# A change to a kernel

A Trainium2 kernel in Tile for eight cores. Each change is traced through the code before it is run; then its result is given, and at the end why.

## The inputs

From the reference program:

~~~python
kernel_name = 'mk_macaron_d1_jaxref_r2_359466'
~~~

The reference program's inputs, by name, type and shape, before any split over the cores:

~~~text
L0_attn_x: bfloat16 [8, 2048, 512]
L0_attn_Wa: bfloat16 [512, 512]
L0_attn_Wx: bfloat16 [512, 512]
L0_attn_ba: bfloat16 [512]
L0_attn_bx: bfloat16 [512]
L0_attn_Lam: bfloat16 [512]
L0_ffn_Wq: bfloat16 [512, 512]
L0_ffn_routers: bfloat16 [255, 512]
L0_ffn_leaf_keys: bfloat16 [256, 512]
L0_ffn_leaf_values: bfloat16 [256, 512]
L0_ffn_Wout_w: bfloat16 [512, 512]
L0_ffn_Wout_b: bfloat16 [512]
~~~

## The kernel

This version passes the check below.

~~~python
import math
import ml_dtypes
import numpy as np
import concourse.bass as bass
import concourse.tile as tile
from concourse import mybir
from concourse.libnrt import (
    PhysicalAddress,
    get_dma_mask_from_physical,
    logical_to_physical_core_id,
)
dt = mybir.dt
A = mybir.AluOpType
F = mybir.ActivationFunctionType
BF, FH, F32, I32 = dt.bfloat16, dt.float16, dt.float32, dt.int32
T = 2048
D = 512
EPS = 1e-5
LN8 = math.log(8.0)
CHUNKS = [256, 512, 512, 512, 256]
LAT = 0.2
def input_shard_spec():
    return {"L0_attn_x": (("core_a", "core_b", "hbm"), None, None)}
def _bitrev(v, bits):
    r = 0
    for _ in range(bits):
        r = (r << 1) | (v & 1)
        v >>= 1
    return r
def _tables():
    pa = np.zeros((128, 128), np.float32)
    pb = np.zeros((128, 128), np.float32)
    for l in range(7):
        for p in range(2**l):
            pa[2**l - 1 + _bitrev(p, l), 2**l + p] = 1.0
    for p in range(128):
        pb[_bitrev(p, 7), p] = 1.0
    p8 = np.zeros((256, 256), np.float32)
    s = 2.0**-9
    for p in range(128):
        left, right = _bitrev(p, 8), _bitrev(p + 128, 8)
        p8[left, p] = s
        p8[right, p] = s
        p8[right, 128 + p] = s
        p8[left, 128 + p] = -s
    ident = np.eye(128, dtype=np.float32)
    tab = np.concatenate([ident, pa, pb, p8[:128], p8[128:]], axis=1)
    return tab.astype(ml_dtypes.bfloat16)
class Buf:
    def __init__(self, pool, tag, shape, dtype, cap, tile_=None):
        self.pool, self.tag, self.shape, self.dtype, self.cap = pool, tag, shape, dtype, cap
        self.t = tile_
        self.users = 0
        self.placed = tile_ is not None
    def __getitem__(self, ix):
        if self.t is None:
            self.t = self.pool.tile(list(self.shape), self.dtype, name=self.tag, tag=self.tag, bufs=self.cap)
        return self.t[ix]
class Plan:
    def __init__(self):
        self.ops = []
        self.w, self.r = {}, {}
    def op(self, engs, fn, r=(), w=(), table=None, bias=0.0):
        o = dict(i=len(self.ops), engs=engs, fn=fn, table=table, bias=bias, deps=set(), succ=[])
        def norm(items):
            return [(it, None) if isinstance(it, Buf) else it for it in items]
        def over(d, b, part):
            m = d.get(id(b), {})
            return [e for p, e in m.items() if part is None or p is None or p == part]
        r, w = norm(r), norm(w)
        for b, p in r:
            for e in over(self.w, b, p):
                o["deps"].update(e)
        for b, p in w:
            for e in over(self.w, b, p) + over(self.r, b, p):
                o["deps"].update(e)
        for b, p in r:
            self.r.setdefault(id(b), {}).setdefault(p, set()).add(o["i"])
        for b, p in w:
            if p is None:
                self.r[id(b)] = {}
                self.w[id(b)] = {None: {o["i"]}}
            else:
                self.r.get(id(b), {}).pop(p, None)
                self.w.setdefault(id(b), {})[p] = {o["i"]}
        o["deps"].discard(o["i"])
        o["bufs"] = list({id(b): b for b, _ in r + w}.values())
        for b in o["bufs"]:
            b.users += 1
        self.ops.append(o)
        return o
    def schedule(self):
        ops = self.ops
        for o in ops:
            for d in o["deps"]:
                ops[d]["succ"].append(o["i"])
        for o in reversed(ops):
            c = min(o["engs"].values())
            o["prio"] = c + LAT + max([ops[j]["prio"] for j in o["succ"]], default=0.0)
        for o in ops:
            o["key"] = -(o["prio"] + o["bias"])
        nd = {o["i"]: len(o["deps"]) for o in ops}
        ready_at = {o["i"]: 0.0 for o in ops}
        cand = {o["i"] for o in ops if nd[o["i"]] == 0}
        engines = {e for o in ops for e in o["engs"]}
        free = {e: 0.0 for e in engines}
        used, freed_at = {}, {}
        left = {}
        table = "gen"
        order = []
        t = 0.0
        pending = []
        def backlog(a, o):
            return sum(
                ops[j]["engs"][a]
                for j in cand
                if j != o["i"] and a in ops[j]["engs"] and ready_at[j] <= t + 0.5 and (len(ops[j]["engs"]) == 1 or ops[j]["key"] < o["key"])
            )
        while cand:
            pending.sort(key=lambda z: z[0])
            while pending and pending[0][0] <= t + 1e-9:
                _, tag = pending.pop(0)
                used[tag] -= 1
            did = False
            for e in sorted(engines, key=lambda z: free[z]):
                if free[e] > t + 1e-9:
                    continue
                best = None
                for i in sorted(cand, key=lambda j: (ops[j]["key"], j)):
                    o = ops[i]
                    if e not in o["engs"] or ready_at[i] > t + 1e-9:
                        continue
                    need = {}
                    for b in o["bufs"]:
                        if not b.placed:
                            need[(b.tag, b.cap)] = need.get((b.tag, b.cap), 0) + 1
                    if any(used.get(tg, 0) + n > cap for (tg, cap), n in need.items()):
                        continue
                    c = o["engs"][e]
                    if any(max(free[a], t) + backlog(a, o) + ca + 0.3 < t + c for a, ca in o["engs"].items() if a != e):
                        continue
                    best = o
                    break
                if best is None:
                    continue
                o = best
                did = True
                c = o["engs"][e]
                if e == "A" and o["table"] and o["table"] != table:
                    c += 1.3
                    table = o["table"]
                for b in o["bufs"]:
                    if not b.placed:
                        b.placed = True
                        used[b.tag] = used.get(b.tag, 0) + 1
                        left[id(b)] = b.users
                end = t + c
                free[e] = end
                order.append((o, e, t, end))
                cand.discard(o["i"])
                for b in o["bufs"]:
                    if id(b) in left:
                        left[id(b)] -= 1
                        if left[id(b)] == 0:
                            pending.append((max(end, freed_at.get(id(b), 0)) + LAT, b.tag))
                        freed_at[id(b)] = max(end, freed_at.get(id(b), 0))
                for j in o["succ"]:
                    nd[j] -= 1
                    ready_at[j] = max(ready_at[j], end + LAT)
                    if nd[j] == 0:
                        cand.add(j)
            if not did:
                nxt = [ready_at[i] for i in cand if ready_at[i] > t + 1e-9]
                nxt += [f for f in free.values() if f > t + 1e-9] + [p[0] for p in pending if p[0] > t + 1e-9]
                if not nxt:
                    raise RuntimeError(f"plan stuck at {t}: {[(ops[i]['engs'], [b.tag for b in ops[i]['bufs']]) for i in cand]}")
                t = min(nxt)
        assert len(order) == len(ops)
        self.span = max(z[3] for z in order)
        return order
def kernel(tc, ins, outs):
    nc = tc.nc
    eng = {"V": nc.vector, "A": nc.scalar, "P": nc.gpsimd, "T": nc.tensor, "S": nc.sync}
    PE, S = nc.tensor, nc.scalar
    x = ins["L0_attn_x"]
    out = outs[0]
    table = nc.inline_tensor(_tables(), name="own_tables")
    nch = len(CHUNKS)
    starts = [sum(CHUNKS[:k]) for k in range(nch)]
    recv = nc.dram_tensor("own_recv", [7, T, D], BF)
    pl = Plan()
    op = pl.op
    def v2(n):
        return 0.07 + n * 0.00053
    def v4(n):
        return 0.07 + n * 0.00027
    def v1(n):
        return 0.07 + n * 0.00105
    def ap(n):
        return (n + 61) / 1200.0 + 0.02
    def asb(n):
        return (n + 112) / 1200.0 + 0.02
    def pt2(n):
        return 0.1 + n * 0.002
    def pts(n):
        return 0.2 + n * 0.00083
    def mm_(n, cnt=1):
        return cnt * max(0.027, n / 2000.0)
    with (
        tc.sbuf_pool(name="const", bufs=1) as cp,
        tc.sbuf_pool(name="work", bufs=1) as wp,
        tc.psum_pool(name="ps", bufs=1) as pp,
    ):
        def const(name, shape, d):
            return Buf(cp, name, shape, d, 1, cp.tile(list(shape), d, name=name))
        tab = const("tab", [128, 896], BF)
        identh = const("identh", [128, 128], FH)
        GT = const("GT", [128, 4, 256], BF)
        GTc = const("GTc", [128, 4, 256], BF)
        Wa = const("Wa", [128, 4, D], BF)
        Wx = const("Wx", [128, 4, D], BF)
        M = const("M", [128, 2, D], BF)
        Mc = const("Mc", [128, 2, D], BF)
        rm = const("rm", [128, 2], FH)
        onesd = const("onesd", [128, 1], BF)
        brow = const("brow", [1, D], BF)
        krow = const("krow", [1, 128], BF)
        vec = const("vec", [128, 3, 4], BF)
        hba = const("hba", [128, 4], F32)
        hbx = const("hbx", [128, 4], F32)
        cexp = const("cexp", [128, 4], F32)
        quarter = const("quarter", [128, 1], F32)
        ident = tab[:, 0:128]
        def big(tag, cap, d=BF):
            return Buf(wp, tag, [128, 4, 512], d, cap)
        def sm(tag, n, cap, d=F32):
            return Buf(wp, tag, [128, n], d, cap)
        def ps(d=F32, n=512):
            return Buf(pp, "ps", [128, n], d, 8)
        xs = []
        for k in range(nch):
            xs.append(Buf(wp, "x%d" % k, None, BF, 1, wp.tile([128, CHUNKS[k] // 128, 512], BF, name="x%d" % k)))
        Wq = Buf(wp, "tr", None, BF, 3, wp.tile([128, 4, 512], BF, name="Wq"))
        rt = Buf(wp, "ti", None, BF, 3, wp.tile([128, 4, 512], BF, name="rt"))
        Wo = Buf(wp, "at", None, BF, 3, wp.tile([128, 4, 512], BF, name="Wo"))
        def ld(q, done, buf, part, dst, src):
            eng[q].dma_start(out=dst, in_=src)
            op({"D%d" % len(pl.ops): done}, lambda e: None, w=[(buf, part) if part is not None else buf])
        def ldx(q, done, k):
            C, s0 = CHUNKS[k], starts[k]
            ld(q, done, xs[k], None, xs[k][:, :, :], x[0, s0 : s0 + C, :].rearrange("(j p) d -> p j d", p=128))
        ld("S", 2.5, rt, "r0", rt[0:127, 0, :], ins["L0_ffn_routers"][0:127, :])
        ld("A", 2.5, tab, None, tab[:, :], table[:, :])
        ld("S", 3.0, rt, "r1", rt[:, 1, :], ins["L0_ffn_routers"][127:255, :])
        ldx("A", 3.5, 0)
        ld("S", 5.0, Wq, None, Wq[:, :, :], ins["L0_ffn_Wq"].rearrange("(b p) d -> p b d", p=128))
        ld("A", 6.0, rt, "lv", rt[:, 2:4, :], ins["L0_ffn_leaf_values"].rearrange("(b p) d -> p b d", p=128))
        ld("S", 7.0, Wo, None, Wo[:, :, :], ins["L0_ffn_Wout_w"].rearrange("(b p) d -> p b d", p=128))
        with nc.allow_non_contiguous_dma("small vectors"):
            for i, nm in enumerate(("L0_attn_ba", "L0_attn_bx", "L0_attn_Lam")):
                ld("P", 9.0, vec, i, vec[:, i, :], ins[nm].rearrange("(b p) -> p b", p=128))
        ld("P", 9.0, brow, None, brow[:, :], ins["L0_ffn_Wout_b"].rearrange("(o d) -> o d", o=1))
        ldx("S", 9.0, 1)
        ld("A", 10.0, Wa, None, Wa[:, :, :], ins["L0_attn_Wa"].rearrange("(b p) d -> p b d", p=128))
        ld("A", 11.5, Wx, None, Wx[:, :, :], ins["L0_attn_Wx"].rearrange("(b p) d -> p b d", p=128))
        for k in range(2, nch):
            ldx("S", 11.5 + 1.5 * (k - 1), k)
        op({"V": 0.3}, lambda e: (e.memset(krow[:, :], 2.0**-8), e.memset(onesd[:, :], 1.0 / D), e.memset(quarter[:, :], 0.25)), w=[krow, onesd, quarter])
        def copy(e, dst, src):
            if e is S:
                e.copy(dst, src)
            else:
                e.tensor_copy(dst, src)
        op({"V": 0.11}, lambda e: e.tensor_copy(identh[:, :], ident), r=[tab], w=[identh])
        wmv = sm("wmv", 8, 1)
        wst = sm("wst", 24, 1)
        wnb = Buf(wp, "wnb", [128, 4], BF, 1)
        rT = Buf(wp, "t", [128, 4, 256], BF, 3)
        for b in range(4):
            p_ = ps()
            def f(e, b=b, p_=p_):
                e.matmul(p_[:, 0:128], lhsT=rt[0:127, 0, b * 128 : (b + 1) * 128], rhs=tab[0:127, 128:256], start=True, stop=True)
                e.matmul(p_[:, 128:256], lhsT=rt[:, 1, b * 128 : (b + 1) * 128], rhs=tab[:, 256:384], start=True, stop=True)
            op({"T": mm_(128, 4)}, f, r=[(rt, "r0"), (rt, "r1"), tab], w=[p_], bias=50)
            op({"A": ap(256), "V": v1(256)}, lambda e, b=b, p_=p_: copy(e, rT[:, b, :], p_[:, 0:256]), r=[p_], w=[(rT, b)], bias=50)
        for b in range(4):
            def f(e, b=b):
                e.bn_stats(wst[:, b * 6 : b * 6 + 6], Wq[:, b, :])
                e.bn_aggr(wmv[:, 2 * b : 2 * b + 2], wst[:, b * 6 : b * 6 + 6])
            op({"V": 0.7}, f, r=[Wq], w=[(wst, b), (wmv, b)])
        op({"V": 0.07}, lambda e: e.tensor_scalar(wnb[:, :], wmv[:, 0:8].rearrange("p (b t) -> p b t", t=2)[:, :, 0], -1.0, None, A.mult), r=[wmv], w=[wnb])
        for b in range(4):
            p_ = ps()
            def f(e, b=b, p_=p_):
                for q in range(4):
                    e.matmul(p_[:, 0:256], lhsT=Wq[:, q, b * 128 : (b + 1) * 128], rhs=rT[:, q, :], start=(q == 0), stop=(q == 3))
            op({"T": mm_(256, 6)}, f, r=[Wq, rT], w=[p_], bias=50)
            op({"A": ap(256), "V": v1(256)}, lambda e, b=b, p_=p_: copy(e, GT[:, b, :], p_[:, 0:256]), r=[p_], w=[(GT, b)], bias=50)
        for b in range(4):
            p_ = ps()
            def f(e, b=b, p_=p_):
                for q in range(4):
                    e.matmul(p_[:, 0:256], lhsT=Wq[:, q, b * 128 : (b + 1) * 128], rhs=rT[:, q, :], start=(q == 0), stop=False)
                for q in range(4):
                    e.matmul(p_[:, 0:256], lhsT=wnb[:, q : q + 1].broadcast_to([128, 128]), rhs=rT[:, q, :], start=False, stop=(q == 3))
            op({"T": mm_(256, 8)}, f, r=[Wq, rT, wnb], w=[p_])
            op({"A": ap(256), "V": v1(256)}, lambda e, b=b, p_=p_: copy(e, GTc[:, b, :], p_[:, 0:256]), r=[p_], w=[(GTc, b)])
        op({"V": 0.1}, lambda e: e.memset(GTc[:, :, 0:1], 1.0 / D), w=[GTc])
        lvT = Buf(wp, "t", [128, 4, 256], BF, 3)
        for b in range(4):
            p_ = ps()
            def f(e, b=b, p_=p_):
                for h in range(2):
                    e.matmul(p_[:, 0:256], lhsT=rt[:, 2 + h, b * 128 : (b + 1) * 128], rhs=tab[:, 384 + h * 256 : 640 + h * 256], start=(h == 0), stop=(h == 1))
            op({"T": mm_(256, 3)}, f, r=[(rt, "lv"), tab], w=[p_])
            op({"A": ap(256), "V": v1(256)}, lambda e, b=b, p_=p_: copy(e, lvT[:, b, :], p_[:, 0:256]), r=[p_], w=[(lvT, b)])
        WoT = big("s", 3)
        for h in range(2):
            p_ = ps(BF, 1024)
            def f(e, h=h, p_=p_):
                for bb in range(2):
                    for o in range(4):
                        b = 2 * h + bb
                        e.transpose(p_[:, bb * 512 + o * 128 : bb * 512 + (o + 1) * 128], Wo[:, o, b * 128 : (b + 1) * 128], ident)
            op({"T": mm_(128, 8)}, f, r=[Wo, tab], w=[p_])
            op({"V": 0.6, "A": ap(1024)}, lambda e, h=h, p_=p_: copy(e, WoT[:, 2 * h : 2 * h + 2, :], p_[:, :].rearrange("p (b c) -> p b c", b=2)), r=[p_], w=[(WoT, h)])
        mst = sm("mst", 12, 1)
        mmv = sm("mmv", 4, 1)
        for h in range(2):
            p_ = ps()
            def f(e, h=h, p_=p_):
                for b in range(4):
                    e.matmul(p_[:, :], lhsT=lvT[:, b, h * 128 : (h + 1) * 128], rhs=WoT[:, b, :], start=(b == 0), stop=(b == 3 and h == 1))
                if h == 0:
                    e.matmul(p_[:, :], lhsT=krow[:, :], rhs=brow[:, :], start=False, stop=True)
            op({"T": mm_(512, 5)}, f, r=[lvT, WoT, krow, brow], w=[p_])
            def g(e, h=h, p_=p_):
                e.bn_stats(mst[:, 6 * h : 6 * h + 6], p_[:, :])
                e.bn_aggr(mmv[:, 2 * h : 2 * h + 2], mst[:, 6 * h : 6 * h + 6])
            op({"V": 0.75}, g, r=[p_], w=[(mst, h), (mmv, h)])
            op({"A": ap(512)}, lambda e, h=h, p_=p_: e.copy(M[:, h, :], p_[:, :]), r=[p_], w=[(M, h)])
            op({"V": 0.65}, lambda e, h=h, p_=p_: e.tensor_scalar(Mc[:, h, :], p_[:, :], mmv[:, 2 * h : 2 * h + 1], None, A.subtract), r=[p_, (mmv, h)], w=[(Mc, h)])
        op({"V": 0.07}, lambda e: e.tensor_copy(rm[:, :], mmv[:, 0:4].rearrange("p (b t) -> p b t", t=2)[:, :, 0]), r=[mmv], w=[rm])
        l1, l2 = sm("l1", 4, 1), sm("l2", 4, 1)
        def f(e):
            e.tensor_scalar(hba[:, :], vec[:, 0, :], 0.5, None, A.mult)
            e.tensor_scalar(hbx[:, :], vec[:, 1, :], 0.5, None, A.mult)
            e.tensor_scalar(l2[:, :], vec[:, 2, :], 0.0, -0.5 * LN8, A.min, A.add)
        op({"V": 0.21}, f, r=[vec], w=[hba, hbx, l2])
        def f(e):
            e.activation(l1[:, :], vec[:, 2, :], F.Abs)
            e.activation(l1[:, :], l1[:, :], F.Exp, scale=-1.0)
            e.activation(l1[:, :], l1[:, :], F.Ln, bias=1.0)
        op({"A": 3.5}, f, r=[vec], w=[l1], bias=-20)
        op({"V": 0.07}, lambda e: e.tensor_tensor(cexp[:, :], l2[:, :], l1[:, :], A.subtract), r=[l1, l2], w=[cexp])
        def rsqrt(v, n, tag):
            h = sm(tag + "h", 4, 2, I32)
            y = sm(tag + "y", 4, 2)
            a = sm(tag + "a", 4, 2)
            c = {"V": 0.08}
            op(c, lambda e: e.tensor_scalar(h[:, :n], v[:, :n].bitcast(I32), 1, None, A.logical_shift_right), r=[v], w=[h])
            op(c, lambda e: e.tensor_scalar(y[:, :n].bitcast(I32), h[:, :n], -1.0, float(0x5F3759DF), A.mult, A.add), r=[h], w=[y])
            for _ in range(2):
                op(c, lambda e: e.scalar_tensor_tensor(a[:, :n], y[:, :n], -0.5, y[:, :n], A.mult, A.mult), r=[y], w=[a])
                op(c, lambda e: e.tensor_tensor(a[:, :n], a[:, :n], v[:, :n], A.mult), r=[a, v], w=[a])
                op(c, lambda e: e.scalar_tensor_tensor(y[:, :n], a[:, :n], 1.5, y[:, :n], A.add, A.mult), r=[a, y], w=[y])
            return y
        def stage_ln1(k):
            nj = CHUNKS[k] // 128
            xt = xs[k]
            st = sm("bst", 24, 2)
            mv = sm("mv", 8, nch)
            nm = sm("nm", 4, 2)
            for j in range(nj):
                def f(e, j=j):
                    e.bn_stats(st[:, 6 * j : 6 * j + 6], xt[:, j, :])
                    e.bn_aggr(mv[:, 2 * j : 2 * j + 2], st[:, 6 * j : 6 * j + 6])
                    e.tensor_scalar(nm[:, j : j + 1], mv[:, 2 * j : 2 * j + 1], -1.0, None, A.mult)
                op({"V": 0.77}, f, r=[(xt, j)], w=[(st, j), (mv, j), (nm, j)])
                def g(e, j=j):
                    if e is S:
                        e.activation(xt[:, j, :], xt[:, j, :], F.Identity, bias=nm[:, j : j + 1])
                    else:
                        e.tensor_scalar(xt[:, j, :], xt[:, j, :], mv[:, 2 * j : 2 * j + 1], None, A.subtract)
                op({"V": 0.26, "A": asb(512) + 0.09}, g, r=[(mv, j), (nm, j), (xt, j)], w=[(xt, j)])
            v = sm("v1", 4, 2)
            op({"V": 0.08}, lambda e: e.tensor_scalar(v[:, :nj], mv[:, : 2 * nj].rearrange("p (b t) -> p b t", t=2)[:, :, 1], 1.0, EPS, A.mult, A.add), r=[mv], w=[v])
            y = rsqrt(v, nj, "r1")
            hr = sm("hr1", 4, 3)
            op({"V": 0.08}, lambda e: e.tensor_scalar(hr[:, :nj], y[:, :nj], 0.5, None, A.mult), r=[y], w=[hr])
            xcT = big("xcT", 3)
            for h in range((nj + 1) // 2):
                w = min(2, nj - h * 2)
                p_ = ps(BF, 1024)
                def f(e, h=h, w=w, p_=p_):
                    for jj in range(w):
                        for b in range(4):
                            e.transpose(p_[:, b * 256 + jj * 128 : b * 256 + (jj + 1) * 128], xt[:, 2 * h + jj, b * 128 : (b + 1) * 128], ident)
                op({"T": mm_(128, 4 * w)}, f, r=[(xt, 2 * h + jj) for jj in range(w)] + [tab], w=[p_])
                def g(e, h=h, w=w, p_=p_):
                    copy(e, xcT[:, :, h * 256 : h * 256 + w * 128], p_[:, :].rearrange("p (b c) -> p b c", b=4)[:, :, : w * 128])
                op({"V": 0.07 + w * 0.27, "A": ap(512 * w)}, g, r=[p_], w=[(xcT, h)])
            return dict(mv=mv, hr=hr, xcT=xcT)
        def gate_z(k, xT, G, parts):
            nj = CHUNKS[k] // 128
            zs = []
            for h in range((nj + 1) // 2):
                z = ps()
                zs.append(z)
                w = min(2, nj - 2 * h)
                def f(e, h=h, w=w, z=z):
                    for jj in range(w):
                        j = 2 * h + jj
                        for b in range(4):
                            e.matmul(z[:, jj * 256 : (jj + 1) * 256], lhsT=xT[:, b, j * 128 : (j + 1) * 128], rhs=G[:, b, :], start=(b == 0), stop=(b == 3))
                op({"T": mm_(256, 4 * w)}, f, r=[(xT, h) if parts else xT, G], w=[z])
            return zs
        def tree(k, zs, hr):
            C = CHUNKS[k]
            nj = C // 128
            t = Buf(wp, "t", [128, 4, 256], FH, 3)
            f_ = Buf(wp, "f", [128, 4, 2, 128], FH, 3)
            U = Buf(wp, "U", [128, 4, 256], FH, 3)
            ua = Buf(wp, "ua", [128, 4, 64], FH, 2)
            ub = Buf(wp, "ub", [128, 4, 64], FH, 2)
            for j in range(nj):
                op({"A": ap(256) + 0.09}, lambda e, j=j: e.activation(t[:, j, :], zs[j // 2][:, (j % 2) * 256 : (j % 2 + 1) * 256], F.Tanh, scale=hr[:, j : j + 1]), r=[zs[j // 2], hr], w=[(t, j)], table="gen")
            for i, sg in ((0, -1.0), (1, 1.0)):
                op({"P": pts(nj * 128), "V": v4(nj * 128)}, lambda e, i=i, sg=sg: e.tensor_scalar(f_[:, :nj, i, :], t[:, :nj, 0:128], sg, 1.0, A.mult, A.add), r=[t], w=[(f_, i)])
            cur = f_
            for l in range(1, 7):
                n = 2**l
                dst = U if l == 6 else (ua if l % 2 else ub)
                def g(e, n=n, dst=dst, cur=cur):
                    c = f_[:, :nj, :, 1] if cur is f_ else cur[:, :nj, 0:n]
                    e.tensor_tensor(
                        dst[:, :nj, 0 : 2 * n].rearrange("p j (s n) -> p j s n", s=2),
                        c.unsqueeze(2).broadcast_to([128, nj, 2, n]),
                        f_[:, :nj, :, n : 2 * n],
                        A.mult,
                    )
                op({"V": v2(nj * 2 * n)}, g, r=[cur if cur is f_ else (cur, "a"), f_], w=[(dst, "a")])
                cur = dst
            op({"V": v2(nj * 128)}, lambda e: e.tensor_tensor(U[:, :nj, 128:256], U[:, :nj, 0:128], t[:, :nj, 128:256], A.mult), r=[(U, "a"), t], w=[(U, "b")])
            UT = Buf(wp, "UT", [128, 2, 512], FH, 3)
            p_ = ps(FH, 1024)
            for h in range(2):
                def g(e, h=h):
                    for j in range(nj):
                        e.transpose(p_[:, h * 512 + j * 128 : h * 512 + (j + 1) * 128], U[:, j, h * 128 : (h + 1) * 128], identh[:, :])
                op({"T": mm_(128, nj)}, g, r=[(U, "ab"[h]), identh], w=[(p_, h)])
            op({"A": ap(2 * C), "V": 0.07 + 2 * C * 0.00053}, lambda e: copy(e, UT[:, :, :C], p_[:, :].rearrange("p (h c) -> p h c", h=2)[:, :, :C]), r=[p_], w=[UT])
            return UT
        def squares(k, src, tagcap):
            C = CHUNKS[k]
            nj = C // 128
            sq = big("sq", tagcap)
            def fn(e, b):
                if e is S:
                    e.activation(sq[:, b, :C], src[:, b, :C], F.Square)
                else:
                    e.tensor_tensor(sq[:, b, :C], src[:, b, :C], src[:, b, :C], A.mult)
            for b in range(4):
                op({"P": pt2(C), "A": asb(C), "V": v2(C)}, lambda e, b=b: fn(e, b), r=[(src, b)], w=[(sq, b)])
            s2 = ps()
            def g(e):
                for j in range(nj):
                    for b in range(4):
                        e.matmul(s2[:, j : j + 1], lhsT=sq[:, b, j * 128 : (j + 1) * 128], rhs=onesd[:, :], start=(b == 0), stop=(b == 3))
            op({"T": 0.027 * 4 * nj}, g, r=[sq, onesd], w=[s2])
            return s2
        def stage_ffn1(k, ln):
            C = CHUNKS[k]
            nj = C // 128
            xcT, mv = ln["xcT"], ln["mv"]
            UT = tree(k, gate_z(k, xcT, GT, True), ln["hr"])
            x1T = big("x1T", 4)
            for b in range(4):
                p_ = ps()
                def f(e, b=b, p_=p_):
                    for h in range(2):
                        e.matmul(p_[:, :C], lhsT=Mc[:, h, b * 128 : (b + 1) * 128], rhs=UT[:, h, :C], start=(h == 0), stop=(h == 1))
                op({"T": mm_(C, 2)}, f, r=[Mc, UT], w=[p_])
                op({"V": v1(C)}, lambda e, b=b, p_=p_: e.tensor_tensor(x1T[:, b, :C], p_[:, :C], xcT[:, b, :C], A.add), r=[p_, xcT], w=[(x1T, b)])
            st = ps()
            def f(e):
                for j in range(nj):
                    for h in range(2):
                        e.matmul(st[:, j : j + 1], lhsT=UT[:, h, j * 128 : (j + 1) * 128], rhs=rm[:, h : h + 1], start=(h == 0), stop=(h == 1))
            op({"T": 0.027 * 2 * nj}, f, r=[UT, rm], w=[st])
            mean1 = sm("mean1", 4, 4)
            op({"V": 0.08}, lambda e: e.tensor_tensor(mean1[:, :nj], st[:, :nj], mv[:, : 2 * nj].rearrange("p (b t) -> p b t", t=2)[:, :, 0], A.add), r=[st, mv], w=[mean1])
            s2 = squares(k, x1T, 2)
            v = sm("v2", 4, 2)
            op({"V": 0.08}, lambda e: e.tensor_scalar(v[:, :nj], s2[:, :nj], 1.0, EPS, A.mult, A.add), r=[s2], w=[v])
            y = rsqrt(v, nj, "r2")
            rb = sm("rb", 4, 2, BF)
            op({"V": 0.08}, lambda e: e.tensor_copy(rb[:, :nj], y[:, :nj]), r=[y], w=[rb])
            bc = ps()
            def f(e):
                for j in range(nj):
                    e.matmul(bc[:, j * 128 : (j + 1) * 128], lhsT=rb[:, j : j + 1].broadcast_to([128, 128]), rhs=ident, start=True, stop=True)
            op({"T": mm_(128, nj)}, f, r=[rb, tab], w=[bc])
            B = sm("B", 512, 2, BF)
            op({"A": ap(C), "V": v1(C)}, lambda e: copy(e, B[:, :C], bc[:, :C]), r=[bc], w=[B])
            xn = big("xn", 3, FH)
            for h in range(2):
                op({"V": v2(2 * C)}, lambda e, h=h: e.tensor_tensor(xn[:, 2 * h : 2 * h + 2, :C], x1T[:, 2 * h : 2 * h + 2, :C], B[:, :C].unsqueeze(1).broadcast_to([128, 2, C]), A.mult), r=[x1T, B], w=[(xn, h)])
            return dict(mean1=mean1, x1T=x1T, xn=xn)
        ys = []
        def stage_lru(k, f1):
            C = CHUNKS[k]
            xn, x1T = f1["xn"], f1["x1T"]
            tr, ti, at = big("tr", 3, FH), big("ti", 3, FH), big("at", 3, FH)
            s = big("s", 3, FH)
            yt = big("y", 2, FH)
            x2T = big("x2T", 3)
            for W, hb_, dst in ((Wa, hba, tr), (Wx, hbx, ti)):
                for m in range(4):
                    p_ = ps()
                    def f(e, m=m, p_=p_, W=W):
                        for b in range(4):
                            e.matmul(p_[:, :C], lhsT=W[:, b, m * 128 : (m + 1) * 128], rhs=xn[:, b, :C], start=(b == 0), stop=(b == 3))
                    op({"T": mm_(C, 4)}, f, r=[W, xn], w=[p_])
                    op({"A": ap(C) + 0.09}, lambda e, m=m, p_=p_, hb_=hb_, dst=dst: e.activation(dst[:, m, :C], p_[:, :C], F.Tanh, bias=hb_[:, m : m + 1], scale=0.5), r=[p_, hb_], w=[(dst, m)], table="gen")
            for m in range(4):
                op({"A": asb(C) + 0.09}, lambda e, m=m: e.activation(at[:, m, :C], tr[:, m, :C], F.Exp, bias=cexp[:, m : m + 1], scale=-0.5 * LN8), r=[(tr, m), cexp], w=[(at, m)], table="gen")
                op({"P": pt2(C), "V": v2(C)}, lambda e, m=m: e.tensor_tensor(s[:, m, :C], at[:, m, :C], at[:, m, :C], A.mult), r=[(at, m)], w=[(s, m)])
            op({"A": asb(4 * C) + 0.09}, lambda e: e.activation(s[:, :, :C], s[:, :, :C], F.Sqrt, bias=quarter[:, :], scale=-0.25), r=[s, quarter], w=[s], table="sqrt")
            for h in range(2):
                hs = slice(2 * h, 2 * h + 2)
                op({"P": pts(2 * C), "V": v4(2 * C)}, lambda e, hs=hs: e.tensor_scalar(ti[:, hs, :C], ti[:, hs, :C], 1.0, 1.0, A.mult, A.add), r=[(ti, 2 * h), (ti, 2 * h + 1)], w=[(ti, 2 * h), (ti, 2 * h + 1)])
                op({"V": v2(2 * C)}, lambda e, hs=hs: e.tensor_tensor(ti[:, hs, :C], ti[:, hs, :C], xn[:, hs, :C], A.mult), r=[(ti, 2 * h), (ti, 2 * h + 1), xn], w=[(ti, 2 * h), (ti, 2 * h + 1)])
            for m in range(4):
                op({"V": v2(C), "P": pt2(C)}, lambda e, m=m: e.tensor_tensor(s[:, m, :C], s[:, m, :C], ti[:, m, :C], A.mult), r=[(s, m), (ti, m)], w=[(s, m)])
                def f(e, m=m):
                    init = 0.0 if k == 0 else ys[k - 1][:, m, CHUNKS[k - 1] - 1 : CHUNKS[k - 1]]
                    e.tensor_tensor_scan(yt[:, m, :C], at[:, m, :C], s[:, m, :C], init, A.mult, A.add)
                op({"V": 0.07 + C * 0.0021}, f, r=[(at, m), (s, m)] + ([(ys[k - 1], m)] if k else []), w=[(yt, m)])
                op({"V": v2(C), "P": pt2(C)}, lambda e, m=m: e.tensor_tensor(x2T[:, m, :C], x1T[:, m, :C], yt[:, m, :C], A.add), r=[(x1T, m), (yt, m)], w=[(x2T, m)])
            ys.append(yt)
            return x2T
        def stage_ffn2(k, f1, x2T):
            C = CHUNKS[k]
            nj = C // 128
            mean1 = f1["mean1"]
            s2 = squares(k, x2T, 2)
            zs = gate_z(k, x2T, GTc, False)
            v = sm("v3", 4, 2)
            m3 = sm("m3", 4, 2)
            for h, z in enumerate(zs):
                w = min(2, nj - 2 * h)
                def f(e, h=h, z=z, w=w):
                    e.tensor_copy(m3[:, 2 * h : 2 * h + w], z[:, :].rearrange("p (j n) -> p j n", j=2)[:, :w, 0])
                op({"V": 0.08}, f, r=[z], w=[(m3, h)])
            op({"V": 0.08}, lambda e: e.scalar_tensor_tensor(v[:, :nj], m3[:, :nj], -1.0, m3[:, :nj], A.mult, A.mult), r=[m3], w=[v])
            op({"V": 0.08}, lambda e: e.scalar_tensor_tensor(v[:, :nj], s2[:, :nj], EPS, v[:, :nj], A.add, A.add), r=[s2, v], w=[v])
            y = rsqrt(v, nj, "r3")
            hr = sm("hr3", 4, 2)
            op({"V": 0.08}, lambda e: e.tensor_scalar(hr[:, :nj], y[:, :nj], 0.5, None, A.mult), r=[y], w=[hr])
            UT = tree(k, zs, hr)
            o = big("o", 3)
            for j in range(nj):
                p_ = ps()
                def f(e, j=j, p_=p_):
                    for h in range(2):
                        e.matmul(p_[:, :], lhsT=UT[:, h, j * 128 : (j + 1) * 128], rhs=M[:, h, :], start=(h == 0), stop=False)
                    for b in range(4):
                        e.matmul(p_[:, b * 128 : (b + 1) * 128], lhsT=x2T[:, b, j * 128 : (j + 1) * 128], rhs=ident, start=False, stop=(b == 3))
                op({"T": mm_(512, 3)}, f, r=[UT, M, x2T, tab], w=[p_])
                def g(e, j=j, p_=p_):
                    if e is S:
                        e.activation(o[:, j, :], p_[:, :], F.Identity, bias=mean1[:, j : j + 1])
                    else:
                        e.tensor_scalar(o[:, j, :], p_[:, :], mean1[:, j : j + 1], None, A.add)
                op({"A": ap(512) + 0.09, "V": 0.65}, g, r=[p_, mean1], w=[(o, j)])
            return o
        with tc.collective(
            replica_groups=[list(range(8))],
            shared_outs=[recv[:, :, :]],
            sems=nch,
            entry_for_body_only=False,
        ) as cc:
            outq = Buf(None, "outq", None, None, 9, 0)
            def send(k, o):
                C, s0 = CHUNKS[k], starts[k]
                nj = C // 128
                def f(e):
                    for arm in tc.SwitchCoreId([mybir.EngineType.Pool, mybir.EngineType.SP], n=128):
                        rank = arm.logical % 8
                        base = arm.logical - rank
                        me = int(arm)
                        if rank == 0:
                            if k == 0:
                                cc.wait_entry_barrier(synchronizes=[])
                            inc = 0
                            for r in range(1, 8):
                                src = logical_to_physical_core_id(base + r)
                                inc += bin(get_dma_mask_from_physical(src, me)).count("1")
                            cc.wait_inc(cc.sems[k], inc, acquire=[recv[:, s0 : s0 + C, :]])
                            nc.sync.dma_start(
                                out=out[0, s0 : s0 + C, :].rearrange("(j p) d -> p j d", p=128),
                                in_=o[:, :nj, :],
                            )
                            nc.sync.dma_start(out=out[1:8, s0 : s0 + C, :], in_=recv[:, s0 : s0 + C, :])
                        else:
                            dst = logical_to_physical_core_id(base)
                            pa = PhysicalAddress.from_phys(dst, node_id=arm.pa.node_id)
                            cc.remote_dma(
                                recv[rank - 1, s0 : s0 + C, :].rearrange("(j p) d -> p j d", p=128),
                                o[:, :nj, :],
                                remote_sem=cc.sems[k],
                                pid=pa.pnc,
                                routing_id=pa.rid,
                                dma_engine_mask=get_dma_mask_from_physical(me, dst),
                            )
                b = Buf(None, "sent%d" % k, None, None, 9, 0)
                op({"P": 0.5}, f, r=[o], w=[b])
                b2 = Buf(None, "arrived%d" % k, None, None, 9, 0)
                op({"L%d" % k: 5.0 + 5.0 * C / 512}, lambda e: None, r=[b], w=[b2])
                op({"out": 13.0 * C / 512}, lambda e: None, r=[b2], w=[outq])
            for k in range(nch):
                ln = stage_ln1(k)
                f1 = stage_ffn1(k, ln)
                x2T = stage_lru(k, f1)
                send(k, stage_ffn2(k, f1, x2T))
            order = pl.schedule()
            print("PLANSPAN", pl.span)
            with tc.manual_schedule():
                for o, e, _, _ in order:
                    o["fn"](eng.get(e))
~~~

## The check

Each version is built for the chip and then run in the instruction-level simulator with its race detector on. The run must end, and the outputs must be finite and agree with the reference within bounds. A version can fail by a data race, a semaphore race, a deadlock, NaN or inf, wrong values, a read of memory that it has not written, or a refusal by the build. The simulator fills memory that was never written with NaN and refuses most reads of bytes that still belong to an earlier tile. Tile gives a tile its slot at its first write; tiles of one tag take their slots in the order in which the code first writes them, while other ready work may be reordered; a deadlock over slots is found when the kernel is built. The race detector takes semaphore waits and drains, with what follows from them, as order. Queue order serves between TensorE's matmuls and transposes, except in the row-tile case below; on another engine it does not order a compute instruction's write after an earlier compute instruction's read, whatever the distance. It also counts as data races, when nothing orders them, two engines on one PSUM bank and 32-partition quadrant, reads included; two matmuls from different row tiles of one tiling mode into one bank and quadrant; and two Pool instructions in which different Q7 cores both read or both write the same 16 partitions, the cores being counted from each operand's start partition. A wait on an engine's compute instruction covers its earlier compute instructions. Most reads of SBUF or PSUM bytes last written under another tensor's name are refused, padding included.

## Change 1, to the kernel above

~~~diff
--- before.py
+++ after.py
@@ -19,6 +19,7 @@
 LN8 = math.log(8.0)
 CHUNKS = [256, 512, 512, 512, 256]
 LAT = 0.2
+BIAS = {}
 def input_shard_spec():
     return {"L0_attn_x": (("core_a", "core_b", "hbm"), None, None)}
 def _bitrev(v, bits):
@@ -51,7 +52,7 @@
         self.pool, self.tag, self.shape, self.dtype, self.cap = pool, tag, shape, dtype, cap
         self.t = tile_
         self.users = 0
-        self.placed = tile_ is not None
+        self.placed = self.fixed = tile_ is not None
     def __getitem__(self, ix):
         if self.t is None:
             self.t = self.pool.tile(list(self.shape), self.dtype, name=self.tag, tag=self.tag, bufs=self.cap)
@@ -59,9 +60,10 @@
 class Plan:
     def __init__(self):
         self.ops = []
+        self.stage = "prep"
         self.w, self.r = {}, {}
     def op(self, engs, fn, r=(), w=(), table=None, bias=0.0):
-        o = dict(i=len(self.ops), engs=engs, fn=fn, table=table, bias=bias, deps=set(), succ=[])
+        o = dict(i=len(self.ops), stage=self.stage, engs=engs, fn=fn, table=table, bias=bias, deps=set(), succ=[])
         def norm(items):
             return [(it, None) if isinstance(it, Buf) else it for it in items]
         def over(d, b, part):
@@ -92,13 +94,17 @@
     def schedule(self):
         ops = self.ops
         for o in ops:
+            o["succ"] = []
+            for b in o["bufs"]:
+                b.placed = b.fixed
+        for o in ops:
             for d in o["deps"]:
                 ops[d]["succ"].append(o["i"])
         for o in reversed(ops):
             c = min(o["engs"].values())
             o["prio"] = c + LAT + max([ops[j]["prio"] for j in o["succ"]], default=0.0)
         for o in ops:
-            o["key"] = -(o["prio"] + o["bias"])
+            o["key"] = -(o["prio"] + o["bias"] + BIAS.get(o["stage"], 0.0))
         nd = {o["i"]: len(o["deps"]) for o in ops}
         ready_at = {o["i"]: 0.0 for o in ops}
         cand = {o["i"] for o in ops if nd[o["i"]] == 0}
@@ -353,18 +359,16 @@
             e.activation(l1[:, :], l1[:, :], F.Ln, bias=1.0)
         op({"A": 3.5}, f, r=[vec], w=[l1], bias=-20)
         op({"V": 0.07}, lambda e: e.tensor_tensor(cexp[:, :], l2[:, :], l1[:, :], A.subtract), r=[l1, l2], w=[cexp])
-        def rsqrt(v, n, tag):
-            h = sm(tag + "h", 4, 2, I32)
+        def rsqrt(v, n, tag, out, scale):
             y = sm(tag + "y", 4, 2)
             a = sm(tag + "a", 4, 2)
+            k1 = math.sqrt(3.0 * scale / 8.0)
             c = {"V": 0.08}
-            op(c, lambda e: e.tensor_scalar(h[:, :n], v[:, :n].bitcast(I32), 1, None, A.logical_shift_right), r=[v], w=[h])
-            op(c, lambda e: e.tensor_scalar(y[:, :n].bitcast(I32), h[:, :n], -1.0, float(0x5F3759DF), A.mult, A.add), r=[h], w=[y])
-            for _ in range(2):
-                op(c, lambda e: e.scalar_tensor_tensor(a[:, :n], y[:, :n], -0.5, y[:, :n], A.mult, A.mult), r=[y], w=[a])
-                op(c, lambda e: e.tensor_tensor(a[:, :n], a[:, :n], v[:, :n], A.mult), r=[a, v], w=[a])
-                op(c, lambda e: e.scalar_tensor_tensor(y[:, :n], a[:, :n], 1.5, y[:, :n], A.add, A.mult), r=[a, y], w=[y])
-            return y
+            op(c, lambda e: e.tensor_scalar(y[:, :n].bitcast(I32), v[:, :n].bitcast(I32), -0.5, float(0x5F3759DF), A.mult, A.add), r=[v], w=[y])
+            op(c, lambda e: e.scalar_tensor_tensor(a[:, :n], y[:, :n], k1, v[:, :n], A.mult, A.mult), r=[y, v], w=[a])
+            op(c, lambda e: e.tensor_tensor(a[:, :n], a[:, :n], y[:, :n], A.mult), r=[a, y], w=[a])
+            op(c, lambda e: e.scalar_tensor_tensor(a[:, :n], a[:, :n], -10.0 * scale / 8.0 / k1, a[:, :n], A.add, A.mult), r=[a], w=[a])
+            op(c, lambda e: e.scalar_tensor_tensor(out[:, :n], a[:, :n], 15.0 * scale / 8.0, y[:, :n], A.add, A.mult), r=[a, y], w=[out])
         def stage_ln1(k):
             nj = CHUNKS[k] // 128
             xt = xs[k]
@@ -375,8 +379,10 @@
                 def f(e, j=j):
                     e.bn_stats(st[:, 6 * j : 6 * j + 6], xt[:, j, :])
                     e.bn_aggr(mv[:, 2 * j : 2 * j + 2], st[:, 6 * j : 6 * j + 6])
-                    e.tensor_scalar(nm[:, j : j + 1], mv[:, 2 * j : 2 * j + 1], -1.0, None, A.mult)
-                op({"V": 0.77}, f, r=[(xt, j)], w=[(st, j), (mv, j), (nm, j)])
+                    if j % 2:
+                        e.tensor_scalar(nm[:, j - 1 : j + 1], mv[:, 2 * j - 2 : 2 * j + 2].rearrange("p (b t) -> p b t", t=2)[:, :, 0], -1.0, None, A.mult)
+                op({"V": 0.70 + 0.07 * (j % 2)}, f, r=[(xt, j)], w=[(st, j), (mv, j)] + ([(nm, j - 1), (nm, j)] if j % 2 else []))
+            for j in range(nj):
                 def g(e, j=j):
                     if e is S:
                         e.activation(xt[:, j, :], xt[:, j, :], F.Identity, bias=nm[:, j : j + 1])
@@ -385,9 +391,8 @@
                 op({"V": 0.26, "A": asb(512) + 0.09}, g, r=[(mv, j), (nm, j), (xt, j)], w=[(xt, j)])
             v = sm("v1", 4, 2)
             op({"V": 0.08}, lambda e: e.tensor_scalar(v[:, :nj], mv[:, : 2 * nj].rearrange("p (b t) -> p b t", t=2)[:, :, 1], 1.0, EPS, A.mult, A.add), r=[mv], w=[v])
-            y = rsqrt(v, nj, "r1")
             hr = sm("hr1", 4, 3)
-            op({"V": 0.08}, lambda e: e.tensor_scalar(hr[:, :nj], y[:, :nj], 0.5, None, A.mult), r=[y], w=[hr])
+            rsqrt(v, nj, "r1", hr, 0.5)
             xcT = big("xcT", 3)
             for h in range((nj + 1) // 2):
                 w = min(2, nj - h * 2)
@@ -493,9 +498,8 @@
             s2 = squares(k, x1T, 2)
             v = sm("v2", 4, 2)
             op({"V": 0.08}, lambda e: e.tensor_scalar(v[:, :nj], s2[:, :nj], 1.0, EPS, A.mult, A.add), r=[s2], w=[v])
-            y = rsqrt(v, nj, "r2")
             rb = sm("rb", 4, 2, BF)
-            op({"V": 0.08}, lambda e: e.tensor_copy(rb[:, :nj], y[:, :nj]), r=[y], w=[rb])
+            rsqrt(v, nj, "r2", rb, 1.0)
             bc = ps()
             def f(e):
                 for j in range(nj):
@@ -555,9 +559,8 @@
                 op({"V": 0.08}, f, r=[z], w=[(m3, h)])
             op({"V": 0.08}, lambda e: e.scalar_tensor_tensor(v[:, :nj], m3[:, :nj], -1.0, m3[:, :nj], A.mult, A.mult), r=[m3], w=[v])
             op({"V": 0.08}, lambda e: e.scalar_tensor_tensor(v[:, :nj], s2[:, :nj], EPS, v[:, :nj], A.add, A.add), r=[s2, v], w=[v])
-            y = rsqrt(v, nj, "r3")
             hr = sm("hr3", 4, 2)
-            op({"V": 0.08}, lambda e: e.tensor_scalar(hr[:, :nj], y[:, :nj], 0.5, None, A.mult), r=[y], w=[hr])
+            rsqrt(v, nj, "r3", hr, 0.5)
             UT = tree(k, zs, hr)
             o = big("o", 3)
             for j in range(nj):
@@ -620,9 +623,13 @@
                 op({"L%d" % k: 5.0 + 5.0 * C / 512}, lambda e: None, r=[b], w=[b2])
                 op({"out": 13.0 * C / 512}, lambda e: None, r=[b2], w=[outq])
             for k in range(nch):
+                pl.stage = "ln1.%d" % k
                 ln = stage_ln1(k)
+                pl.stage = "ffn1.%d" % k
                 f1 = stage_ffn1(k, ln)
+                pl.stage = "lru.%d" % k
                 x2T = stage_lru(k, f1)
+                pl.stage = "ffn2.%d" % k
                 send(k, stage_ffn2(k, f1, x2T))
             order = pl.schedule()
             print("PLANSPAN", pl.span)
~~~

### Trace

1. Hunks in order.
 - `BIAS = {}`: a host dictionary, empty.
 - `Buf.__init__`: adds `fixed`, equal to the initial `placed`.
 - `Plan.__init__` and `op`: a `stage` string is stored per op.
 - `schedule`: resets `succ` and `placed`, and adds `BIAS.get(o["stage"], 0.0)` to the key.
 - `rsqrt`: tag `h` goes, the shift goes, two Newton rounds become one higher-order round, and the result goes to `out` with `scale`. Tags `r1y/r1a`, `r2y/r2a`, `r3y/r3a` stay.
 - `stage_ln1`: `nm` is now written two columns at a time, at odd `j`. The subtract ops move to a second loop. Touches `st`, `mv`, `nm`, `xt`.
 - The three `rsqrt` callers pass `hr`, `rb`, `hr`.
 - The final loop sets `pl.stage`.

2. Scheduler reset. Question: does clearing `placed` lose a preplaced buffer? `b.placed = b.fixed`, and `fixed` is true for `const`, `xs`, `Wq`, `rt` and `Wo`. The buffers `sent%d`, `arrived%d` and `outq` pass `0` as `tile_`, and `0 is not None`, so they stay fixed as well. `schedule()` runs once. `succ` was already empty at that point. With `BIAS` empty the key is the old one. Closed.

3. `rsqrt` algebra, with r = v·y².
 - The second op gives a = k1·y·v, and the third a = k1·r.
 - The fourth gives (k1·r − 10·scale/(8·k1))·k1·r = (3/8)·scale·r² − (10/8)·scale·r, since k1² = 3·scale/8.
 - The fifth gives y·scale·(15/8 − 10r/8 + 3r²/8), which is the third-order step for v^-1/2.
 - The seed is off by about 3.5 percent, so r − 1 is about 0.07, and the leftover is near (5/16)·0.07³, about 1e-4. This is small beside bf16 rounding.

4. Seed legality. `v.bitcast(I32)` times −0.5 plus `0x5F3759DF` runs in the fp32 ALU, which the Trainium skill says is exact for integers only below 2^24. Values near 1e9 round to multiples of 64, or 128 above 2^30, out of a mantissa of 2^23, a relative error near 1e-5 in the seed. The old form also passed large integers through fp32 at its second op. Output of `rb` as bf16 is an SBUF write, where a narrow dtype is not restricted. The in-place use of `a` as both inputs and output keeps the same elements. Closed.

5. `rsqrt` slots. `a` is placed only by an op that already holds `y`, so two holders of `a` always include their own `y`. `hr` or `rb` is placed at the last op, as before. Dependencies: r=[v], [y, v], [a, y], [a], [a, y], each naming what the lambda reads. Closed.

6. `stage_ln1`, the stats op. The lines are:
 `if j % 2: e.tensor_scalar(nm[:, j - 1 : j + 1], mv[:, 2 * j - 2 : 2 * j + 2].rearrange(...)[:, :, 0], -1.0, None, A.mult)`
 and
 `r=[(xt, j)], w=[(st, j), (mv, j)] + ([(nm, j - 1), (nm, j)] if j % 2 else [])`.
 At j=1 the function reads mv columns 0 and 2. Column 2 is written two lines earlier in the same function. Column 0 is written by the j=0 op, whose `w` holds `(mv, 0)`. The j=1 op declares only `(xt, 1)` in `r`. Question: does the plan order j=0 before j=1?

7. Dependency sets, from `over`. For the j=1 op the read of `(xt, 1)` meets the load op, which wrote xs[k] whole (part None). Its writes `(st, 1)`, `(mv, 1)`, `(nm, 0)` and `(nm, 1)` meet no earlier entry under an equal part or None, because the j=0 op wrote parts `(st, 0)` and `(mv, 0)`. So `deps` for j=1 holds the load alone. The same holds for j=0. Neither depends on the other, and both receive the same `ready_at`. For k=0 that is 3.5 + 0.2 = 3.7.

8. Which one is picked first? Ties would go to the lower index, but the keys must be computed.
 - Call the stats ops f0 and f1 and the subtract ops g0 and g1.
 - f0's successors: g0 (reads `(mv, 0)`), the `v1` op (reads all of `mv`), and the later `mean1` op (reads all of `mv`).
 - f1's successors: g0 (reads `(nm, 0)`, which f1 writes), g1, the `v1` op, and the `mean1` op.
 - f1's successors therefore include every one of f0's, so the maximum over f1's is at least as large.
 - Costs: `{"V": 0.70 + 0.07 * (j % 2)}`, so f0 has 0.70 and f1 has 0.77.
 - `prio` = c + LAT + max(successors), so f1 exceeds f0 by at least 0.07. Both stage biases are 0.0 and both op biases are 0.0.
 - `key` is minus the priority, and `sorted(cand, key=lambda j: (ops[j]["key"], j))` takes the smallest key first. f1 comes before f0.

9. Can slots or the engine test turn this round? For k=0, f1 needs one slot each of `bst` (cap 2), `mv` (cap 5) and `nm` (cap 2).
 - A full `nm` would skip f1 and let f0 go first, but chunks 1 and later load later: `ldx("S", 9.0, 1)` gives chunk 1 a ready time of 9.2.
 - At 3.7, with nothing placed, no cap blocks f1.
 - If V is busy at 3.7, the comparison is made when it frees, with the same keys. The backlog test loops over `a != e`, and each op has V alone, so it never fires.
 - f1 is taken first for chunk 0 well before chunk 1 can hold an `nm`.

10. Emission. `for o, e, _, _ in order: o["fn"](eng.get(e))` runs inside `tc.manual_schedule()`, so f1's instructions are traced first:
 - `bn_stats(st[:, 6:12], ...)`.
 - `bn_aggr(mv[:, 2:4], ...)`, the first write to this `mv` tile, which gives it its slot.
 - `tensor_scalar(nm[:, 0:2], mv[:, 0:4] columns 0 and 2, ...)`.
 Column 0 has had no writer at that point. f0's `bn_aggr(mv[:, 0:2], ...)` is traced later, so dependency tracking can see it only as a write after the read. No semaphore can bring it forward.

11. What do the bytes hold? `mv` has `nch` = 5 slots and five chunks, so chunk 0's slot was never used by an earlier `mv` tile, and nothing else has written column 0 under this name. The read meets memory that was never written, which the simulator fills with NaN. The product would put NaN in `nm[:, 0]`, which `F.Identity, bias=nm[:, j : j + 1]` adds if g0 is put on ScalarE. On VectorE g0 uses `mv` instead. The bad read is made either way.

12. Middle and last trips. In a 512 chunk, f3 outranks f2 in the same way (0.77 against 0.70, with g2 and g3 behind the same transpose op), and it reads mv column 4 before f2 writes it. In the last chunk (nj=2) the pair f1, f0 repeats unless `nm` is full just then.

13. Deadlock over `st` and `nm`, now placed at different ops: a chunk holding `nm` without `st` has finished its stats and can run its subtracts, which need no further slot. Closed. The collective hunk only sets `pl.stage`; its waits and increments are unaltered.

14. Weighing. The arithmetic, the reset and the slots hold. The undeclared read of `(mv, j - 1)` fails because the extra 0.07 puts the odd op ahead of the even one, and for chunk 0 that follows from the printed keys. The forecast is that the first fault met is the read of an unwritten `mv` column in chunk 0's `nm` instruction. A NaN reported downstream is the second possibility.

Verdict before the run: it reads memory that it has not written, or goes out of bounds (chance of passing: 4 in 100).

### Result

The version read memory that it had not written, or went out of bounds.

~~~text
concourse.bass_interp.WorkerFailure: Worker process crashed during simulation: 1 (exit code 1), 2 (exit code 1), 3 (exit code 1), 4 (exit code 1), 5 (exit code 1), 6 (exit code 1), 7 (exit code 1), 8 (exit code 1)
Worker 1 raised RuntimeError: Attempt to read data for sbuf tensor mv_164 (id: 33) accessed memory that's partially uninitialized
(The other workers' errors are in this exception's `raised`, and on stderr.)
~~~

## Trying a fix

Step 6 found the undeclared read, and steps 7 to 10 its order: the odd stats op reads the even column of `mv` before `bn_aggr` writes it. The message's `mv_164`, "partially uninitialized", fits that tile with only its odd pair written. The repair has to declare `(mv, j - 1)`.

~~~diff
--- before.py
+++ after.py
@@ -382,5 +382,5 @@
                     if j % 2:
                         e.tensor_scalar(nm[:, j - 1 : j + 1], mv[:, 2 * j - 2 : 2 * j + 2].rearrange("p (b t) -> p b t", t=2)[:, :, 0], -1.0, None, A.mult)
-                op({"V": 0.70 + 0.07 * (j % 2)}, f, r=[(xt, j)], w=[(st, j), (mv, j)] + ([(nm, j - 1), (nm, j)] if j % 2 else []))
+                op({"V": 0.70 + 0.07 * (j % 2)}, f, r=[(xt, j)] + ([(mv, j - 1)] if j % 2 else []), w=[(st, j), (mv, j)] + ([(nm, j - 1), (nm, j)] if j % 2 else []))
             for j in range(nj):
                 def g(e, j=j):
~~~

With `(mv, j - 1)` in `r`, the even op enters the odd op's `deps`, so it is emitted first and column `2 * j - 2` is written before the read. Every chunk has an even `nj`, so each pair is complete. The remaining risks are the new plan order, in which an even op may hold `st` and `mv` while its partner waits for an `nm` slot, and the accuracy of the single-round `rsqrt`. An `nm` holder needs only its own chunk's progress, so a stuck plan looks unlikely. Chance of passing: 85 in 100.

The patched version passed the check.

The pass confirms that the added `(mv, j - 1)` edge cures the fault, and the new plan order built without a slot deadlock; the patched version was not run on a chip. The edge is the data flow itself, so it adds no more order than needed and gives up only the freedom to run the odd stats op first. The pass does not prove the new `rsqrt` or the batched `nm` hunk alone. No other printed reader of `mv` lacks its part.

## Why change 1 failed

With no edge in `deps`, the kernel's `key` sort alone set the order of the two stats ops. Tile keeps the data dependencies of the traced order and does not move a later write ahead of an earlier read of the same bytes. Before the change, each stats op read only the `mv` column that it had just written, and the other readers of `mv` declared their reads.

A chip would be harmed too (not run): `nm` would hold in its even columns a mean made of old bytes, and x would be shifted in the even blocks whose subtraction runs on ScalarE; the VectorE branch reads `mv` instead.

The trace in hindsight. The forecast was right. Steps 7 and 8 decided it, and both hold. Step 9 rests partly on judgement, since "well before chunk 1 can hold an" `nm` slot was not computed from a full plan. The result settles step 14's second possibility: the run stopped at the read itself, not at a NaN downstream. The message does not say which chunk the tile belongs to, so chunk 0 stays likely. The patched version keeps the new `rsqrt`, the schedule reset and the slot counts, and its pass agrees with steps 2 to 5 and 13.

To carry over. When an op in a hand-declared dependency plan is batched to read what a sibling op writes, check that its `r` list names that part. Then compute the sort keys, because a higher cost on the batched op can put it first.
